# A change to a kernel

A Trainium2 kernel in raw Bass. Each change is traced through the code before it is run; then its result is given, and at the end why.

## The inputs

The reference program's inputs, by name, type and shape:

~~~text
x: float32 [1250, 768]
src: int32 [40000]
dst: int32 [40000]
edge_type_3: int32 [40000]
node_type_3: int32 [1250]
L0_gnn_node_emb: float32 [3, 128]
L0_gnn_w_rel1: float32 [3, 896, 896]
L0_gnn_w_root1: float32 [896, 896]
L0_gnn_b1: float32 [896]
L0_gnn_w_rel2: float32 [3, 896, 768]
L0_gnn_w_root2: float32 [896, 768]
L0_gnn_b2: float32 [768]
L0_gnn_w_rel3: float32 [3, 768, 768]
L0_gnn_w_root3: float32 [768, 768]
L0_gnn_b3: float32 [768]
L0_ffn_router_w: float32 [768, 8]
L0_ffn_wi: float32 [8, 768, 384]
L0_ffn_wo: float32 [8, 384, 768]
L1_gnn_W: float32 [768, 768]
L1_gnn_b: float32 [768]
L1_ffn_norm1_w: float32 [768]
L1_ffn_norm1_b: float32 [768]
L1_ffn_qkv_w: float32 [2304, 768]
L1_ffn_qkv_b: float32 [2304]
L1_ffn_proj_w: float32 [768, 768]
L1_ffn_proj_b: float32 [768]
L1_ffn_norm2_w: float32 [768]
L1_ffn_norm2_b: float32 [768]
L1_ffn_w_gate: float32 [768, 8]
L1_ffn_W1: float32 [8, 768, 384]
L1_ffn_b1: float32 [8, 384]
L1_ffn_W2: float32 [8, 384, 768]
L1_ffn_b2: float32 [8, 768]
~~~

## The kernel

This version passes the check below. Parts that the changes do not touch are left out, as marked.

~~~python
from contextlib import ExitStack
import concourse.bass as bass
from concourse import mybir
F32, F16 = mybir.dt.float32, mybir.dt.float16
I32, U32, U16 = mybir.dt.int32, mybir.dt.uint32, mybir.dt.uint16
ALU = mybir.AluOpType
ACT = mybir.ActivationFunctionType
AX_X = mybir.AxisListType.X
N = 1250
TP = 125
NT = N // TP
D = 768
KD = D // 128
NREL = 3
EP = 125
NBUCKET = NREL * NT
EXPERTS = 8
HID = 384
KH = HID // 128
HEADS = 12
HD = 64
QC = 2 * TP
LAYERS = ((6, 896, "1"), (7, 768, "2"), (6, 768, "3"))
WMAX = 7 * 384
TYPE_ROWS = 35
NODE_COLS = ((0, 418), (418, 416), (834, 416))
BANKS3 = ((0, 512), (512, 512), (1024, 226))
PICKS = {"m0": 1, "m1": 2}
SLOT_TILES = {tag: (n * N + 127 * EXPERTS) // 128 for tag, n in PICKS.items()}
TABLE_COLS = {tag: n + 1 for tag, n in SLOT_TILES.items()}
PACKED_OVER = 4
SPREAD = ((0, 112), (112, TP))
PARTS = 16 * len(SPREAD)
HALF = N // 2
HALVES = 2 * NBUCKET
UNIT = 3
# ... lines 37 to 42 stand in the diff
    EJ = E // EP
    UNITS = E // (UNIT * 128) + HALVES + 1
    ETILES = UNIT * UNITS
    ctx = ExitStack()
    with ctx:
        sems = {}
        def sem(name):
            if name not in sems:
                sems[name] = ctx.enter_context(nc.semaphore(name))
            return sems[name]
        def sb(name, shape, dt=F32, scope=ctx):
            return scope.enter_context(nc.sbuf_tensor(name, shape, dt))
        ident = sb("ident", [128, 128])
        bias_b = sb("bias_b", [128, 896])
        inv_cnt = sb("inv_cnt", [128, NT, NREL])
        dinv = sb("dinv", [128, NT])
        stats = sb("stats", [128, NT, 2, 6])
        meanvar = sb("meanvar", [128, NT, 2])
        rstd = sb("rstd", [128, NT])
        scaled = sb("scaled", [128, NT])
        two_rstd = sb("two_rstd", [128, NT, 2])
        minus_half = sb("minus_half", [128, NT])
        gates = sb("gates", [128, NT, EXPERTS])
        token = sb("token", [128, NT])
        ident16 = sb("ident16", [128, 128], F16)
        one_of = sb("one_of", [128, 128], F16)
        before = sb("before", [128, 128], F16)
        ones_col = sb("ones_col", [128, 2], F16)
        eye8 = sb("eye8", [128, EXPERTS])
        emb_t = sb("emb_t", [128, TYPE_ROWS])
        top_val = sb("top_val", [128, NT, 8])
        top_idx = sb("top_idx", [128, NT, 8], U32)
        top_idx_f = sb("top_idx_f", [128, NT, 8])
        logit = sb("logit", [128, NT, EXPERTS])
        row_max = sb("row_max", [128, 2, NT], F16)
        soft = sb("soft", [128, NT, EXPERTS])
        share = sb("share", [128, 4, NT])
        recip = sb("recip", [128, 2])
        router32 = sb("router32", [128, KD, EXPERTS])
        router_hi = sb("router_hi", [128, KD, EXPERTS], F16)
        router_lo = sb("router_lo", [128, KD, EXPERTS], F16)
        pidx = sb("pidx", [128, 4])
        tstart_i = sb("tstart_i", [128, HALVES + 1], I32)
        wraw = sb("wraw", [128, WMAX])
        whi = sb("whi", [128, 2, WMAX], F16)
        wlo = sb("wlo", [128, 2, WMAX], F16)
        qk_bias = sb("qk_bias", [128, 12])
        b1_cols = sb("b1_cols", [128, EXPERTS * KH])
        mt = ExitStack()
        rows_ring = sb("rows_ring", [128, 3, 2 * D], F16, mt)
        out_ring = sb("out_ring", [128, 2, D], F32, mt)
        gt_hi = sb("gt_hi", [128, KD, 128], F16, mt)
        gt_lo = sb("gt_lo", [128, KD, 128], F16, mt)
        ht_hi = sb("ht_hi", [128, KH, 128], F16, mt)
        ht_lo = sb("ht_lo", [128, KH, 128], F16, mt)
        gelu32 = sb("gelu32", [128, KH, 128], F32, mt)
        chosen = sb("chosen", [128, 2, NT, EXPERTS], F32, mt)
        chosen16 = sb("chosen16", [128, NT, EXPERTS], F16, mt)
        expert_slot = sb("expert_slot", [128, NT, EXPERTS], F32, mt)
        picked_slot = sb("picked_slot", [128, NT, EXPERTS], F32, mt)
        token_slot = sb("token_slot", [128, 2, NT], F32, mt)
        token_slot_i = sb("token_slot_i", [128, 3, 2, NT], I32, mt)
        token_addr_f = sb("token_addr_f", [128, 2, NT], F32, mt)
        token_addr = sb("token_addr", [128, 2, NT], U32, mt)
        records = sb("records", [128, 2, NT, 4], F32, mt)
        expert_tiles_f = sb("expert_tiles_f", [128, EXPERTS], F32, mt)
        expert_tiles_i = sb("expert_tiles_i", [128, EXPERTS], I32, mt)
        expert_start = sb("expert_start", [128, EXPERTS + 1], F32, mt)
        expert_start_i = sb("expert_start_i", [128, EXPERTS + 1], I32, mt)
        expert_slot0 = sb("expert_slot0", [128, EXPERTS], F32, mt)
        table = sb("table", [128, TABLE_COLS["m1"], 4], F32, mt)
        gather_row = sb("gather_row", [128, TABLE_COLS["m1"]], U32, mt)
        scatter_row = sb("scatter_row", [128, TABLE_COLS["m1"]], U32, mt)
        slot_gate = sb("slot_gate", [128, TABLE_COLS["m1"]], F32, mt)
        mt.close()
        yb = ExitStack()
        second_back = sb("second_back", [128, NT, D], F32, yb)
        yb.close()
        hT_hi = sb("hT_hi", [128, 7, N], F16)
        hT_lo = sb("hT_lo", [128, 7, N], F16)
        hT_hi_flat, hT_lo_flat = (t[:, :, :].rearrange("p k n -> p (k n)") for t in (hT_hi, hT_lo))
        acc = sb("acc", [128, NT, 896])
# ... lines 125 to 132 stand in the diff
        y = ExitStack()
        y_hi = sb("y_hi", [128, NT, 448], F16, y)
        y_lo = sb("y_lo", [128, NT, 448], F16, y)
        edge = ExitStack()
        pad_records = [sb(f"pad_records{i}", [128, cols, 4], F32, edge) for i, cols in enumerate(TABLE_COLS.values())]
        lane_f = sb("lane_f", [128, EJ], F32, edge)
        tile_f = sb("tile_f", [128, EJ], F32, edge)
        dst1 = sb("dst1", [128, EJ], F32, edge)
        src1 = sb("src1", [128, EJ], F32, edge)
        perm_tile = sb("perm_tile", [128, PERM_RING, ETILES + 1], F16, edge)
        perm_dst = sb("perm_dst", [128, PERM_RING, 128], F16, edge)
        perm_src = sb("perm_src", [128, PERM_RING, 128], F16, edge)
        early = ExitStack()
        early_rows = [[sb(f"early_{q}{r}", [128, NT, 448], F16, early) for q in ("hi", "lo")] for r in range(NREL - 1)]
        raw = ExitStack()
        type_raw = sb("type_raw", [128, NREL, 896], F32, raw)
        raw.close()
        early_rows.append([sb(f"early_{q}2", [128, NT, 448], F16, early) for q in ("hi", "lo")])
        early_hi, early_lo = ([e[q] for e in early_rows] for q in range(2))
        early.close()
        e_src = sb("e_src", [128, EJ], I32, edge)
        e_dst = sb("e_dst", [128, EJ], I32, edge)
        e_typ = sb("e_typ", [128, EJ], I32, edge)
        src_tile = sb("src_tile", [128, 2, EJ], I32, edge)
        src_loc = sb("src_loc", [128, EJ], F32, edge)
        kind = sb("kind", [128, EJ], F32, edge)
        second_half = sb("second_half", [128, EJ], F32, edge)
        bucket = sb("bucket", [128, EJ], F16, edge)
        mask = sb("mask", [128, HALVES, EJ], F16, edge)
        pick_col = sb("pick_col", [128, 184], F16, edge)
        pick_row = sb("pick_row", [128, 64], F16, edge)
        earlier = sb("earlier", [128, 128], F16, edge)
        cum = sb("cum", [128, EJ + 1], F32, edge)
        col_i = sb("col_i", [128, EJ], I32, edge)
        col16 = sb("col16", [128, EJ], F16, edge)
        tiles_i = sb("tiles_i", [128, 2], I32, edge)
        tiles_f = sb("tiles_f", [128, 1], F32, edge)
        tiles16 = sb("tiles16", [128, 2], F16, edge)
        first_slot = sb("first_slot", [128, 1], F32, edge)
        slot = sb("slot", [128, 2, EJ], F32, edge)
        slot_i = sb("slot_i", [128, EJ], I32, edge)
        lane_i = sb("lane_i", [128, EJ], I32, edge)
        tile_i = sb("tile_i", [128, EJ], I32, edge)
        root_raw = sb("root_raw", [128, 896], F32, edge)
        edge.close()
        adj_all = sb("adj", [128, NBUCKET * N + 4], F16, y)
        adj = adj_all[:, 0:NBUCKET * N].rearrange("p (b n) -> p b n", n=N)
        y.close()
        e0 = ExitStack()
        stage = sb("stage", [128, 2, D], F32, e0)
        again = sb("again", [128, 2, D], F32, e0)
        ln_w = sb("ln_w", [128, D], F32, e0)
        ln_b = sb("ln_b", [128, D], F32, e0)
        e1 = ExitStack()
        packed_rows = sb("packed_rows", [128, 3, 2, D], F16, e1)
        w2_raw = sb("w2_raw", [128, KH * D], F32, e1)
        w2_hi = sb("w2_hi", [128, 2, KH * D], F16, e1)
        w2_lo = sb("w2_lo", [128, 2, KH * D], F16, e1)
        gate_t = sb("gate_t", [EXPERTS, N], F32, e1)
        b2_rows = sb("b2_rows", [EXPERTS, D], F32, e1)
        e1.close()
        e2 = ExitStack()
        first_back = sb("first_back", [128, NT, D], F32, e2)
        gcn_stage = sb("gcn_stage", [128, 2, D], F32, e2)
        e2.close()
        e0.close()
        gc = ExitStack()
        rows_hi = sb("rows_hi", [128, NT, D], F16, gc)
        rows_lo = sb("rows_lo", [128, NT, D], F16, gc)
        v0_hi = sb("v0_hi", [128, KD * 384], F16, gc)
        v0_lo = sb("v0_lo", [128, KD * 384], F16, gc)
        n1_stage = sb("n1_stage", [128, 2, D], F32, gc)
        gc.close()
        n1 = ExitStack()
        sb("below_n1", [128, 59072], mybir.dt.uint8, n1)
        n1_w = sb("n1_w", [128, D], F32, n1)
        n1_b = sb("n1_b", [128, D], F32, n1)
        n1.close()
        at = ExitStack()
        v_parts = sb("v_parts", [128, NT, HEADS, 129], F16, at)
        q_a = sb("q_a", [128, 2, N], F16, at)
        k_a = sb("k_a", [128, 2, N], F16, at)
        q_b = sb("q_b", [128, 2, N], F16, at)
        k_b = sb("k_b", [128, 2, N], F16, at)
        p32 = sb("p32", [128, 4, 2 * QC], F32, at)
        p_hi = sb("p_hi", [128, 2, NT, QC + 6], F16, at)
        p_lo = sb("p_lo", [128, 2, NT, QC + 6], F16, at)
        o_pair = sb("o_pair", [128, NT, 128], F32, at)
        ot_hi = sb("ot_hi", [128, N], F16, at)
        ot_lo = sb("ot_lo", [128, N], F16, at)
        at.close()
        ps = ctx.enter_context(nc.psum_tensor("ps", [128, 8, 512], F32))
        x3_dram = nc.dram_tensor("x3_dram", [N, D], F32, kind="Internal").ap()
        early_dram = nc.dram_tensor("early_products", [2 * NREL, 2, TP, NT * 448], F16, kind="Internal").ap()
        rows_dram = nc.dram_tensor("token_rows", [N, 2 * D], F16, kind="Internal").ap()
        table_dram, moe_dram = {}, {}
        for tag, cols_ in TABLE_COLS.items():
            table_dram[tag] = nc.dram_tensor(f"table_{tag}", [128 * cols_, 4], F32, kind="Internal").ap()
            moe_dram[tag] = nc.dram_tensor(f"moe_{tag}", [N + 128 * cols_, D], F32, kind="Internal").ap()
        pieces = []
        def piece(src, k, cols, done, value):
            pieces.append((src, k, cols, done, value))
            return len(pieces) - 1
        steps = []
        for L, (K, O, nm) in enumerate(LAYERS):
            Oc = O // 2
            order = [(c, r) for c in range(2) for r in (None, 0, 1, 2)]
            if L == 0:
                order.sort(key=lambda s: s[1] is not None)
            for n, (c, r) in enumerate(order):
                w = a[f"root{nm}"] if r is None else a[f"rel{nm}"][r]
                v = w[0:128 * K, :].rearrange("(k p) n -> p k n", p=128)[:, :, c * Oc:(c + 1) * Oc]
                steps.append((L, c, r, piece(v, K, Oc, "y_full", NT * (8 * L + n + 1))))
        gcn_pieces = [piece(a["gcn_w"].rearrange("(k p) n -> p k n", p=128)[:, :, c * 384:(c + 1) * 384],
# ... lines 247 to 262 left out
        def row(reg3, i, lo, hi, parts=TP):
            return reg3[:parts, bass.ds(i, 1), lo:hi].rearrange("p o n -> p (o n)")
        def cols(t2, start, n, parts=128):
            return t2[:parts, bass.ds(start, n)]
# ... lines 267 to 269 left out
        def all_rows(v, c0=0, c1=None):
            v = v.rearrange("(o d) -> o d", o=1)
            return lambda lo, hi: v[:, c0:c1].broadcast_to([hi - lo, v[:, c0:c1].shape[1]])
# ... lines 273 to 373 left out
        def _(pool):
            pool.iota(pidx[:, 0:1], [[0, 1]], base=0, channel_multiplier=1,
                      allow_small_or_imprecise_dtypes=True).then_inc(sem("iota_ready"), 1)
            pool.iota(iota_n[:, :], [[1, N]], base=0, channel_multiplier=0,
# ... lines 378 to 429 left out
            def move_rows(tag):
                pool.wait_ge(sem("padded"), 32)
                pool.wait_ge(sem("records"), nth(tag))
                for c in range(PICKS[tag]):
                    for m in range(NT):
                        pool.indirect_dma_start(table_dram[tag][:, :],
                                                bass.IndirectOffsetOnAxis(ap=token_addr[:TP, c, m:m + 1], axis=0),
# ... lines 437 to 440 left out
                pool.nop().then_inc(sem(f"{tag}_out_free"), 2)
                def gather(t):
# ... lines 443 to 446 left out
                    pool.indirect_dma_start(rows_ring[:, t % 3, :], None, rows_dram[:, :],
                                            bass.IndirectOffsetOnAxis(ap=gather_row[:, t:t + 1], axis=0)
# ... lines 449 to 451 left out
                for t in range(SLOT_TILES[tag]):
                    if t + 2 < TABLE_COLS[tag]:
                        gather(t + 2)
                    if t:
                        pool.wait_ge(sem(f"{tag}_scattered"), 16 * t)
                        pool.nop().then_inc(sem(f"{tag}_out_free"), 1)
                    pool.wait_ge(sem(f"{tag}_o_left"), t + 2)
                    pool.wait_ge(sem(f"{tag}_o_right"), t + 2)
                    rows_of_tile = bass.IndirectOffsetOnAxis(ap=scatter_row[:, t:t + 1], axis=0)
# ... lines 461 to 486 left out
        def _(act):
# ... lines 488 to 519 left out
            def relational(L, when="late"):
                K, O, nm = LAYERS[L]
                Oc = O // 2
                for n, c, r, g, product, aggregation, stored in parts_of(L, when):
# ... lines 524 to 542 left out
                    if product:
# ... lines 544 to 548 left out
                        if stored:
                            if n + 1 == FIRST_LATE:
                                for q in range(2):
                                    act.wait_ge(sem(f"early_out{q}"), 2 * EARLY_STORES)
                                act.nop().then_inc(sem("adj_free"), 4)
# ... lines 554 to 566 left out
                act.wait_ge(sem("type_full"), n + 1)
                act.activation(type_part(n), ps[0:TYPE_ROWS, type_bank(n), 0:448], ACT.Copy).then_inc(sem("type_high"), 1)
# ... lines 569 to 581 left out
            def adjacency(first, last):
                with act.Fori(first, last) as bq:
                    for q in range(4):
                        act.wait_ge(sem("adj_full"), 4 * bq + q + 1)
                        act.activation(row(adj, 2 * bq + q // 2, HALF * (q % 2), HALF * (q % 2 + 1)),
                                       ps[:TP, 2 * q:2 * q + 2, :].rearrange("p a b -> p (a b)")[:, :HALF],
# ... lines 588 to 614 left out
            def experts(tag):
# ... lines 616 to 620 left out
                def tile(x, t, nxt=lambda *parts: None):
# ... lines 622 to 636 left out
                    act.activation(row(out_ring, t % 2, 0, 384, 128), ps[:, 4, 0:384], ACT.Copy,
                                   scale=slot_gate[:, bass.ds(t, 1)]).then_inc(sem(f"{tag}_o_left"), 1)
# ... lines 639 to 651 left out
                act.nop().then_inc(sem(f"{tag}_o_left"), SLOT_TILES[tag])
# ... lines 653 to 670 left out
            for k in range(KD):
                act.wait_ge(sem("z_full"), 18 * NT + k + 1)
                for q, (c0, w) in enumerate(NODE_COLS):
                    ins = act.activation(hT_hi[:, k, c0:c0 + w], ps[:, 3 * (k % 2) + q, 0:w], ACT.Copy)
# ... lines 675 to 684 left out
            for c in range(2):
                with act.Fori(0, NT // 2) as i:
                    for u in range(2):
                        m = 2 * i + u
                        act.wait_ge(sem("v_biased"), NT * c + m + 1)
                        act.activation(v_parts[:TP, bass.ds(m, 1), 6 * c:6 * c + 6, 0:HD].rearrange("p o h d -> p (o h) d"),
# ... lines 691 to 694 left out
            act.nop().then_inc(sem("exp_done"), 5)
            def queries_keys(j, jobs):
                for n in jobs:
                    which, c = QK_JOBS[n]
                    c0, w = NODE_COLS[c]
# ... lines 700 to 705 left out
                    for hh in range(2):
                        P0 = slice(64 * hh, 64 * hh + 64)
                        p, b = ps[P0, (job - 1) % 2, 0:w], qk_bias[P0, 6 * which + j:6 * which + j + 1]
                        act.activation((q_a, k_a)[which][0:64, hh, c0:c0 + w], p, ACT.Identity, bias=b)
                        act.activation(p32[0:64, 2 * (job % 2) + hh, 0:w], p, ACT.Identity, bias=b).then_inc(sem("qk_moved"), 1)
            queries_keys(0, range(6))
            for j in range(HEADS // 2):
# ... lines 713 to 734 left out
                for t, (c0, w) in enumerate(((0, 500), (500, 500), (1000, 250))):
# ... lines 736 to 738 left out
                    act.activation(ot_hi[:, c0:c0 + w], ps[:, 5 + t, 0:w], ACT.Copy).then_inc(sem("ot_high"), 1)
# ... lines 740 to 759 left out
        def _(dve):
# ... lines 761 to 774 left out
            then(dve.tensor_scalar(ident[:, :], iota_n[:, :128], pidx[:, 0:1], None, ALU.is_equal))
            dve.memset(one_of[:, :], 1.0)
            dve.tensor_scalar(ident16[:, :], iota_n[:, :128], pidx[:, 0:1], None, ALU.is_equal)
            dve.tensor_scalar(pick_col[:, :], iota_n[:, :184], 60.0, None, ALU.is_equal)
            then(dve.tensor_scalar(before[:, :], iota_n[:, :128], pidx[:, 0:1], None, ALU.is_gt))
            dve.scalar_tensor_tensor(pick_col[:, :], iota_n[:, :184], 124.0, pick_col[:, :], ALU.is_equal, ALU.add)
# ... lines 781 to 784 left out
            dve.tensor_scalar(second_half[:EP, :], e_dst[:EP, :], float(HALF), None, ALU.is_ge)
# ... lines 786 to 789 left out
            for b in range(HALVES):
                dve.tensor_scalar(mask[:EP, b, :], bucket[:EP, :], float(b), None, ALU.is_equal).then_inc(sem("masks"), 1)
# ... lines 792 to 798 left out
            then(dve.tensor_scalar(tiles_f[:124, :], tiles_i[:124, 1:2], float(UNIT - 1), 683.0, ALU.add, ALU.mult))
# ... lines 800 to 803 left out
            then(dve.tensor_scalar(first_slot[:124, :], ps[:124, 3, 0:1], 128.0 * UNIT, None, ALU.mult))
# ... lines 805 to 815 left out
            def slots_of_edges():
# ... lines 817 to 822 left out
                dve.nop().then_inc(sem("slots_ready"), 1)
            def permute(j, k):
                dve.wait_ge(sem("perm_free"), j + 1)
                lane = cols(lane_f, j, 1, EP)
                dve.tensor_scalar(perm_tile[:EP, k, 0:ETILES], iota_n[:EP, :ETILES], cols(tile_f, j, 1, EP), None, ALU.is_equal)
                dve.tensor_scalar(perm_dst[:EP, k, :], iota_n[:EP, :128], lane, cols(dst1, j, 1, EP), ALU.is_equal, ALU.mult)
                dve.tensor_scalar(perm_src[:EP, k, :], iota_n[:EP, :128], lane, cols(src1, j, 1, EP), ALU.is_equal, ALU.mult
                                  ).then_inc(sem("perm_ready"), 1)
# ... lines 831 to 888 left out
            dve.tensor_scalar(onehot_rows, type_rows.rearrange("p (n m) -> p m n", m=NT), pidx[0:TYPE_ROWS, 1:2], None,
                              ALU.is_equal).then_inc(sem("types_ready"), 1)
            def types_low(n):
                dve.wait_ge(sem("type_high"), n + 1)
# ... lines 893 to 910 left out
            def relational(L, when="late"):
# ... lines 912 to 914 left out
                for n, c, r, g, product, aggregation, stored in parts_of(L, when):
                    c0, c1 = c * Oc, (c + 1) * Oc
                    y_hi_, y_lo_ = (early_hi[r], early_lo[r]) if stored else (y_hi, y_lo)
                    def left(m):
                        if r is None:
                            dve.wait_ge(sem("y_full"), NT * (8 * L + n) + m + 1)
                            dve.tensor_tensor(row(acc, m, c0, c1), ps[:TP, m % 2, 0:Oc], bias_b[:TP, c0:c1], ALU.add
                                              ).then_inc(sem("y_free"), 1)
                        else:
                            dve.wait_ge(sem("y_high"), NT * (6 * L + 3 * c + r) + m + 1)
                            dve.tensor_tensor(row(y_lo_, m, 0, Oc), ps[:TP, m % 2, 0:Oc], row(y_hi_, m, 0, Oc), ALU.subtract
                                              ).then_inc(sem("y_free"), 1)
                    if when == "early":
                        for m in range(NT):
                            if n:
                                for j in early_columns(n, m):
                                    permute(j, j % PERM_RING)
                            left(m)
                            if 2 <= m < 2 + KD and n + 1 < FIRST_LATE:
                                weights_low(n + 1, m - 2)
                            if n == 1 and m >= 4:
                                types_low(m - 2)
                            if n == 0:
                                for b in range(6 * m, 6 * m + 6):
                                    select(b)
                        if n == 0:
                            slots_of_edges()
                    elif L and n == 0:
                        for m in range(NT + 1):
                            if m < NT:
                                low_parts(f"t{L}", m, K, True)
                            if m:
                                left(m - 1)
                    elif product:
                        with dve.Fori(0, NT // 2) as i:
                            for u in range(2):
                                m = 2 * i + u
                                if r is None:
                                    dve.wait_ge(sem("y_full"), NT * (8 * L + n) + m + 1)
                                    dve.tensor_tensor(row(acc, m, c0, c1), ps[:TP, u, 0:Oc], bias_b[:TP, c0:c1], ALU.add
                                                      ).then_inc(sem("y_free"), 1)
                                else:
                                    dve.wait_ge(sem("y_high"), NT * (6 * L + 3 * c + r) + m + 1)
                                    dve.tensor_tensor(row(y_lo_, m, 0, Oc), ps[:TP, u, 0:Oc], row(y_hi_, m, 0, Oc), ALU.subtract
                                                      ).then_inc(sem("y_free"), 1)
                    if aggregation:
                        z = 3 * c + r
                        dve.wait_ge(sem("y_free"), 2 + NT * (8 * L + n + 1))
                        dve.wait_ge(sem("z_free"), 2 + NT * (6 * L + z))
                        with dve.Fori(0, NT // 2) as i:
                            for u in range(2):
                                m = 2 * i + u
                                dve.wait_ge(sem("z_full"), NT * (6 * L + z) + m + 1)
                                dve.scalar_tensor_tensor(row(acc, m, c0, c1), ps[:TP, 2 + u, 0:Oc],
                                                         row(inv_cnt, m, r, r + 1), row(acc, m, c0, c1),
                                                         ALU.mult, ALU.add).then_inc(sem("z_free"), 1)
                if when == "late":
                    dve.wait_ge(sem("z_free"), 2 + 6 * NT * (L + 1))
            dve.nop().then_inc(sem("y_free"), 2)
            dve.nop().then_inc(sem("z_free"), 2)
            relational(0, "early")
            dve.wait_ge(sem("perm_free"), PERM_RING + EJ)
            for q in range(2):
                ins = dve.tensor_scalar(sorted_f[:, q, :], ps[:, 2 + q, 0:ETILES], -1.0, None, ALU.add)
# ... lines 979 to 987 stand in the diff
                for q in range(GROUP):
                    hi = dve.value_load(tstart_i[0:1, bass.ds(GROUP * bg + q + 1, 1)], min_val=1, max_val=UNITS)
                    with dve.Fori(lo, hi) as t:
                        for u in range(UNIT):
                            onehots(t, u, HALF * (q % 2))
                    lo = hi
            dve.wait_ge(sem("adj_full"), HALVES)
            dve.memset(adj_all[:, NBUCKET * N:], 0.0)
            then(dve.memset(ones_col[:, :], 1.0))
            dve.nop().then_inc(sem("ones_ready"), 1)
            dve.wait_ge(sem("counts"), 1)
            cnt = ps[:TP, 7, 0:NBUCKET].rearrange("p (m r) -> p m r", r=NREL)
            then(dve.tensor_scalar(inv_cnt[:TP, :, :], cnt, 1.0, None, ALU.max))
            then(dve.reciprocal(inv_cnt[:TP, :, :], inv_cnt[:TP, :, :]))
            then(dve.scalar_tensor_tensor(inv_cnt[:TP, :, :], cnt, 1.0, inv_cnt[:TP, :, :], ALU.min, ALU.mult))
            then(dve.tensor_reduce(dinv[:TP, :], cnt, AX_X, ALU.add))
            dve.tensor_scalar(dinv[:TP, :], dinv[:TP, :], 1.0, None, ALU.add).then_inc(sem("variance"), 1)
            relational(0)
            for L in (1, 2):
                relational(L)
            for m in range(NT):
                dve.wait_ge(sem(f"res_in{m // 5}"), PARTS)
                dve.scalar_tensor_tensor(acc[:TP, m, 0:D], acc[:TP, m, 0:D], 0.0, second_back[:TP, m, :], ALU.max, ALU.add
                                         ).then_inc(sem("res_sum"), 1)
            dve.wait_ge(sem("res_sum"), NT)
            def logits_in(tag):
                dve.wait_ge(sem("logits"), NT * nth(tag))
                then(dve.tensor_copy(logit[:TP, :, :], ps[:TP, 3, 0:NT * EXPERTS].rearrange("p (m e) -> p m e", e=EXPERTS)))
                for m in range(NT):
                    ins = dve.max(top_val[:TP, m, :], logit[:TP, m, :])
                then(ins)
                for m in range(NT):
                    ins = dve.max_index(top_idx[:TP, m, :], top_val[:TP, m, :], logit[:TP, m, :])
                then(ins)
                then(dve.tensor_copy(top_idx_f[:TP, :, :], top_idx[:TP, :, :]))
            def router_parts(tag, name, value):
                dve.wait_ge(sem(name), value)
                then(dve.tensor_copy(router_hi[:, :, :], router32[:, :, :]))
                dve.tensor_tensor(router_lo[:, :, :], router32[:, :, :], router_hi[:, :, :], ALU.subtract
                                  ).then_inc(sem("router"), 1)
            def slots(tag):
                picks = PICKS[tag]
                for c in range(picks):
                    for m in range(NT):
                        ins = dve.tensor_scalar(chosen[:TP, c, m, :], eye8[:TP, :], top_idx_f[:TP, m, c:c + 1], None,
                                                ALU.is_equal)
                then(ins)
                if picks == 1:
                    signal(dve.tensor_copy(chosen16[:TP, :, :], chosen[:TP, 0, :, :]), "chosen", nth(tag))
                else:
                    signal(dve.tensor_tensor(chosen16[:TP, :, :], chosen[:TP, 0, :, :], chosen[:TP, 1, :, :], ALU.add),
                           "chosen", nth(tag))
                dve.wait_ge(sem("ranked"), nth(tag))
                then(dve.tensor_scalar(expert_tiles_f[:, :], ps[:, 3, 0:EXPERTS], 127.0, None, ALU.add))
                then(dve.tensor_copy(expert_tiles_i[:, :], expert_tiles_f[:, :]))
                then(dve.tensor_scalar(expert_tiles_i[:, :], expert_tiles_i[:, :], 7, None, ALU.arith_shift_right))
                dve.tensor_scalar(expert_tiles_f[:, :], expert_tiles_i[:, :], 1.0, None, ALU.max)
                then(dve.memset(expert_start[:, 0:1], 0.0))
                for x in range(EXPERTS):
                    then(dve.tensor_tensor(expert_start[:, x + 1:x + 2], expert_start[:, x:x + 1],
                                           expert_tiles_f[:, x:x + 1], ALU.add))
                dve.tensor_copy(expert_start_i[:, :], expert_start[:, :])
                then(dve.tensor_scalar(expert_slot0[:, :], expert_start[:, 0:EXPERTS], 128.0, None, ALU.mult))
                for m in range(NT):
# ... lines 1052 to 1071 left out
                dve.nop().then_inc(sem("records"), 1)
# ... lines 1073 to 1085 left out
            def experts(tag):
# ... lines 1087 to 1091 left out
                dve.nop().then_inc(sem(f"{tag}_table"), 1)
                dve.nop().then_inc(sem(f"{tag}_o_left"), 1)
                dve.nop().then_inc(sem(f"{tag}_o_right"), 1)
                tokens_low(tag, 0)
                def tile(t, nxt=lambda *parts: None):
# ... lines 1097 to 1111 left out
                    dve.tensor_scalar(row(out_ring, t % 2, 384, D, 128), ps[:, 5, 0:384], slot_gate[:, bass.ds(t, 1)],
# ... lines 1113 to 1126 left out
                dve.nop().then_inc(sem(f"{tag}_o_right"), SLOT_TILES[tag])
# ... lines 1128 to 1175 left out
            for k in range(KD):
                dve.wait_ge(sem("sums_high"), k + 1)
                for q, (c0, w) in enumerate(NODE_COLS):
                    ins = dve.tensor_tensor(hT_lo[:, k, c0:c0 + w], ps[:, 3 * (k % 2) + q, 0:w], hT_hi[:, k, c0:c0 + w],
# ... lines 1180 to 1204 left out
            for m in range(NT + 2):
                if m < NT:
                    gcn_row(m)
                if m == NT - 1:
                    dve.nop().then_inc(sem("v_low"), 2)
# ... lines 1210 to 1214 left out
            for c in range(2):
                with dve.Fori(0, NT // 2) as i:
                    for u in range(2):
# ... lines 1218 to 1224 left out
                        vp = lambda lo, hi: v_parts[:TP, bass.ds(m, 1), 6 * c:6 * c + 6, lo:hi].rearrange("p o h d -> p (o h) d")
                        dve.tensor_tensor(vp(HD + 1, 129), v32.rearrange("p (h d) -> p h d", d=HD), vp(0, HD), ALU.subtract
                                          ).then_inc(sem("v_low"), 1)
                if c == 0:
# ... lines 1229 to 1235 left out
                    dve.nop().then_inc(sem("p_low"), 2)
                    dve.nop().then_inc(sem("o_free"), 2)
                    dve.nop().then_inc(sem("pr_free"), 4)
                    dve.nop().then_inc(sem("max_free"), 2)
# ... lines 1240 to 1244 left out
            def queries_keys(j, n):
                which, c = QK_JOBS[n]
                c0, w = NODE_COLS[c]
                dve.wait_ge(sem("qk_moved"), 2 * (6 * j + n + 1))
                hi = (q_a, k_a)[which]
                lo = q_b[0:64, :, c0:c0 + w] if which == 0 else k_a[64:128, :, c0:c0 + w]
                dup = q_a[64:128, :, c0:c0 + w] if which == 0 else k_b[0:64, :, c0:c0 + w]
                dve.tensor_copy(dup, hi[0:64, :, c0:c0 + w])
                at = 2 * ((6 * j + n + 1) % 2)
                dve.tensor_tensor(lo, p32[0:64, at:at + 2, 0:w], hi[0:64, :, c0:c0 + w], ALU.subtract
# ... lines 1255 to 1282 left out
            for j in range(HEADS // 2):
# ... lines 1284 to 1316 left out
                for t, (c0, w) in enumerate(((0, 500), (500, 500), (1000, 250))):
                    dve.wait_ge(sem("ot_high"), 3 * j + t + 1)
                    dve.tensor_tensor(ot_lo[:, c0:c0 + w], ps[:, 5 + t, 0:w], ot_hi[:, c0:c0 + w], ALU.subtract
# ... lines 1320 to 1338 left out
            for m in range(NT):
                dve.tensor_scalar(gates[:TP, m, :], eye8[:TP, :], top_idx_f[:TP, m, 0:1], share[:TP, 2, m:m + 1],
                                  ALU.is_equal, ALU.mult)
                ins = dve.tensor_scalar(soft[:TP, m, :], eye8[:TP, :], top_idx_f[:TP, m, 1:2], share[:TP, 3, m:m + 1],
                                        ALU.is_equal, ALU.mult)
# ... lines 1344 to 1359 left out
        def _(pe):
# ... lines 1361 to 1378 left out
                pe.wait_ge(sem("perm_ready"), j + 1)
# ... lines 1380 to 1441 left out
                          ).then_inc(sem("type_full"), 1)
            def first_product(L, g):
                K, O, nm = LAYERS[L]
                def product(m):
                    w = weights(g)
                    pe.wait_ge(sem("y_free"), NT * 8 * L + m + 1)
                    node_rows(K, m, w, ps[:TP, m % 2, 0:O // 2]).then_inc(sem("y_full"), 1)
                def ready(m):
                    pe.wait_ge(sem("z_free"), 2 + 6 * NT * L - NT + m + 1)
                transposed(f"t{L}", K, from_acc, ready, product=product)
            def relational(L, when="late"):
                K, O, nm = LAYERS[L]
                Oc = O // 2
                for n, c, r, g, product, aggregation, stored in parts_of(L, when):
                    if L and n == 0:
                        first_product(L, g)
                        continue
                    if product:
                        w = weights(g)
                    if when == "early":
                        for m in range(NT):
                            pe.wait_ge(sem("y_free"), NT * n + m + 1)
                            if n == 0:
                                pe.wait_ge(sem("types_ready"), 3)
                            node_rows(K, m, w, ps[:TP, m % 2, 0:Oc], n).then_inc(sem("y_full"), 1)
                            if n == 1 and 3 <= m < 9:
                                types(m - 1)
                            if n == 0:
                                for b in range(6 * m, 6 * m + 6):
                                    rank(b)
                            else:
                                for j in early_columns(n, m):
                                    permute(j, j % PERM_RING)
                        continue
                    with pe.Fori(0, NT // 2) if product else ExitStack() as i:
                        for u in range(2 if product else 0):
                            m = 2 * i + u
                            pe.wait_ge(sem("y_free"), NT * (8 * L + n) + m + 1)
                            node_rows(K, m, w, ps[:TP, u, 0:Oc]).then_inc(sem("y_full"), 1)
                    if not aggregation:
                        continue
                    z = 3 * c + r
                    ys_hi, ys_lo = y_hi, y_lo
                    if stored:
                        ys_hi, ys_lo = early_back_rows(z)
                        pe.wait_ge(sem(f"early_back{z % 2}"), EARLY_STORES * (z // 2 + 1))
                    else:
                        pe.wait_ge(sem("y_free"), NT * (8 * L + n + 1))
                    with pe.Fori(0, NT // 2) as i:
                        for u in range(2):
                            m = 2 * i + u
                            pe.wait_ge(sem("z_free"), NT * (6 * L + z) + m + 1)
                            for s in range(NT):
                                if not stored and s >= NT - 2:
                                    pe.wait_ge(sem("y_free"), 2 + NT * (8 * L + n) + s + 1)
                                x = cols(adj[:, NT * r + s, :], m * TP, TP, TP)
                                pe.matmul(ps[:TP, 2 + u, 0:Oc], x, ys_hi[:TP, s, 0:Oc], start=(s == 0), stop=False)
                                ins = pe.matmul(ps[:TP, 2 + u, 0:Oc], x, ys_lo[:TP, s, 0:Oc], start=False, stop=(s == NT - 1))
                            ins.then_inc(sem("z_full"), 1)
            def from_acc(m, k):
                return acc[:TP, m, 128 * k:128 * (k + 1)]
            def normalized(m):
                pe.wait_ge(sem("h0_ready"), m + 1)
            pe.nop().then_inc(sem("perm_free"), PERM_RING)
            for n in range(2):
                types(n)
# ... lines 1508 to 1514 stand in the diff
                for b in range(GROUP):
                    q = b % 4
                    hi = pe.value_load(tstart_i[0:1, bass.ds(GROUP * bg + b + 1, 1)], min_val=1, max_val=UNITS)
                    pe.wait_ge(sem("adj_free"), GROUP * bg + b + 1)
                    for c, (c0, w) in enumerate(BANKS2):
                        pe.matmul(ps[:TP, 2 * q + c, :w], zeros[:, :TP], zeros[:, :w], start=True, stop=False,
                                  skip_group_check=True)
                    with pe.Fori(lo, hi) as t:
# ... lines 1523 to 1529 stand in the diff
                        ins = pe.matmul(ps[:TP, 2 * q + c, 0:1], zeros[:, :TP], zeros[:, 0:1], start=False, stop=True,
                                        skip_group_check=True)
                    ins.then_inc(sem("adj_full"), 1)
                    lo = hi
            pe.wait_ge(sem("adj_free"), 4 + HALVES)
            pe.wait_ge(sem("ones_ready"), 1)
            for m in range(NT):
                for r in range(NREL):
                    for s in range(NT):
                        c0 = (NT * r + s) * N + m * TP
                        ins = pe.matmul(ps[:, 7, m * NREL + r:m * NREL + r + 1], adj_all[:TP, c0:c0 + 128],
                                        ones_col[:TP, 0:1], start=(s == 0), stop=(s == NT - 1))
            ins.then_inc(sem("counts"), 1)
            relational(0)
            for L in (1, 2):
                relational(L)
            def staged(tag, router=None):
                def ready(m):
                    pe.wait_ge(sem("staged"), staged_before(tag) + m + 1)
                if router:
                    pe.wait_ge(sem("router"), nth(router))
                transposed(tag, KD, lambda m, k: stage[:TP, m % 2, 128 * k:128 * (k + 1)], ready, router)
            def ranks(tag):
                pe.wait_ge(sem("chosen"), nth(tag))
                flat = chosen16[:TP, :, :].rearrange("p m e -> p (m e)")
                pe.matmul(ps[:TP, 2, 0:NT * EXPERTS], before[:TP, 0:TP], flat, start=True, stop=False)
                for d in range(1, NT):
                    pe.matmul(ps[:TP, 2, d * EXPERTS:NT * EXPERTS], one_of[:TP, 0:TP], flat[:, 0:(NT - d) * EXPERTS],
                              start=False, stop=(d == NT - 1))
                for m in range(NT):
                    ins = pe.matmul(ps[:, 3, 0:EXPERTS], one_of[:TP, :], chosen16[:TP, m, :], start=(m == 0), stop=(m == NT - 1))
                ins.then_inc(sem("ranked"), 1)
            def turn_tokens(tag, t):
                pe.wait_ge(sem(f"{tag}_gathered"), 16 * (t + 1))
                for k in range(2 * KD):
                    lhs = row(rows_ring, t % 3, 128 * k, 128 * (k + 1), 128)
                    q = k % KD
                    ins = pe.matmul(ps[:, 2 * (k // KD) + q // 4, (q % 4) * 128:(q % 4 + 1) * 128], lhs, ident16[:, :], start=True, stop=True)
                ins.then_inc(sem(f"{tag}_turned"), 1)
            def experts(tag):
                turn_tokens(tag, 0)
                for x in range(EXPERTS):
                    w1h, w1l = (w[:, x % 2, 0:KD * HID].rearrange("p (k n) -> p k n", k=KD) for w in (whi, wlo))
                    w2h, w2l = (w[:, x % 2, :].rearrange("p (k n) -> p k n", k=KH) for w in (w2_hi, w2_lo))
                    lo = pe.value_load(expert_start_i[0:1, x:x + 1], min_val=0, max_val=SLOT_TILES[tag])
                    hi = pe.value_load(expert_start_i[0:1, x + 1:x + 2], min_val=1, max_val=SLOT_TILES[tag])
                    pe.wait_ge(sem("w1_split"), 3 * (block_of(tag) + x + 1))
                    pe.wait_ge(sem("w2_split"), 3 * (block_of(tag) + x + 1))
                    with pe.Fori(lo, hi) as t:
                        pe.wait_ge(sem(f"{tag}_tokens_high"), t + 1)
                        pe.wait_ge(sem(f"{tag}_tokens_low"), t + 1)
                        for hc in range(KH):
                            f = slice(128 * hc, 128 * hc + 128)
                            if hc == 2:
                                pe.wait_ge(sem(f"{tag}_h_low"), KH * t + 1)
                            for k in range(KD):
                                p = ps[:, 6 + hc % 2, 0:128]
                                pe.matmul(p, w1h[:, k, f], gt_hi[:, k, :], start=(k == 0), stop=False)
                                pe.matmul(p, w1h[:, k, f], gt_lo[:, k, :], start=False, stop=False)
                                ins = pe.matmul(p, w1l[:, k, f], gt_hi[:, k, :], start=False, stop=(k == KD - 1))
                            ins.then_inc(sem(f"{tag}_h_full"), 1)
                        turn_tokens(tag, t + 1)
                        pe.wait_ge(sem(f"{tag}_h_low"), KH * (t + 1))
                        pe.wait_ge(sem(f"{tag}_o_left"), t + 1)
# ... lines 1594 to 1602 left out
                pe.nop().then_inc(sem(f"{tag}_turned"), TABLE_COLS[tag])
# ... lines 1604 to 1607 left out
            def source_sums(k, s):
                pe.wait_ge(sem("y_free"), 2 + 24 * NT + s + 1)
                for x in (rows_hi, rows_lo):
                    for q, (c0, w) in enumerate(NODE_COLS):
                        ins = pe.matmul(ps[:, 3 * (k % 2) + q, 0:w], x[:TP, s, 128 * k:128 * (k + 1)],
                                        adj[:TP, 2 * NT + s, c0:c0 + w], start=(s == 0 and x is rows_hi),
# ... lines 1614 to 1659 left out
            pe.nop().then_inc(sem("pv_full"), 4)
            pe.wait_ge(sem("v_low"), 2 + 2 * NT)
            def queries_keys(j, n):
                wh, wl = weights(qk_pieces[j])
                which, c = QK_JOBS[n]
                c0, w = NODE_COLS[c]
# ... lines 1666 to 1672 left out
                for k in range(KD):
                    pe.matmul(p, wh[:, k, f], hT_hi[:, k, c0:c0 + w], start=(k == 0), stop=False)
                    pe.matmul(p, wh[:, k, f], hT_lo[:, k, c0:c0 + w], start=False, stop=False)
                    ins = pe.matmul(p, wl[:, k, f], hT_hi[:, k, c0:c0 + w], start=False, stop=(k == KD - 1))
                ins.then_inc(sem("qk_full"), 1)
            def maxima(j, tiles):
                for i in tiles:
# ... lines 1680 to 1682 left out
                    for c, (c0, w) in enumerate(BANKS3):
                        ins = pe.matmul(ps[:TP, max_bank(i) + c, :w], q_a[:, h2, t * TP:(t + 1) * TP],
                                        k_a[:, h2, c0:c0 + w], start=True, stop=True)
# ... lines 1686 to 1705 left out
            for j in range(HEADS // 2):
# ... lines 1707 to 1714 left out
                def scores(qc, h2):
                    n = 10 * j + 2 * qc + h2
                    for kp in range(5):
                        pe.wait_ge(sem("exp_done"), 5 * n + kp + 1)
                        for e in range(2):
                            kt = 2 * kp + e
                            p = ps[:TP, kp, QC * e:QC * (e + 1)]
                            pe.matmul(p, k_a[:, h2, kt * TP:(kt + 1) * TP], q_a[:, h2, bass.ds(qc * QC, QC)],
                                      start=True, stop=False)
                            ins = pe.matmul(p, k_b[0:96, h2, kt * TP:(kt + 1) * TP], q_b[0:96, h2, bass.ds(qc * QC, QC)],
# ... lines 1725 to 1814 left out
~~~

## The check

Each version is built for the chip and then run in the instruction-level simulator with its race detector on. The run must end, and the outputs must be finite and agree with the reference within bounds. A version can fail by a data race, a semaphore race, a deadlock, NaN or inf, wrong values, a read of memory that it has not written, or a refusal by the build. The simulator fills memory that was never written with NaN and refuses most reads of bytes that still belong to an earlier tile.

## Change 1, to the kernel above

~~~diff
--- before.py
+++ after.py
@@ -37,6 +37,7 @@
 PERM = 5
 PERM_RING = 7
 GROUP = 20
+SETS = 2
 BANKS2 = ((0, 512), (512, HALF - 512))
 def build(nc, a, out):
     E = a["src"].shape[0]
@@ -125,8 +126,8 @@
         onehot = ExitStack()
         iota_n = sb("iota_n", [128, N], F16, onehot)
         sorted_f = sb("sorted_f", [128, 2, ETILES], F32, onehot)
-        oh_dst = sb("oh_dst", [128, UNIT, HALF + 1], F16, onehot)
-        oh_src = sb("oh_src", [128, UNIT, TP + 1], F16, onehot)
+        oh_dst = sb("oh_dst", [128, SETS * UNIT, HALF + 1], F16, onehot)
+        oh_src = sb("oh_src", [128, SETS * UNIT, TP + 1], F16, onehot)
         zeros = sb("zeros", [128, 512], F16, onehot)
         type_rel = sb("type_rel", [64, 2 * NREL, 448], F16, onehot)
         onehot.close()
@@ -979,9 +980,10 @@
             then(ins)
             def onehots(t, u, c0):
                 e = UNIT * t + u
+                k = bass.ds(t % SETS * UNIT + u, 1)
                 dve.wait_ge(sem("onehot_free"), e + 1)
-                dve.tensor_scalar(oh_src[:, u, 0:TP], iota_n[:, :TP], sorted_f[:, 1, bass.ds(e, 1)], None, ALU.is_equal)
-                dve.tensor_scalar(oh_dst[:, u, 0:HALF], iota_n[:, c0:c0 + HALF], sorted_f[:, 0, bass.ds(e, 1)],
+                dve.tensor_scalar(oh_src[:, k, 0:TP], iota_n[:, :TP], sorted_f[:, 1, bass.ds(e, 1)], None, ALU.is_equal)
+                dve.tensor_scalar(oh_dst[:, k, 0:HALF], iota_n[:, c0:c0 + HALF], sorted_f[:, 0, bass.ds(e, 1)],
                                   None, ALU.is_equal).then_inc(sem("onehot_ready"), 1)
             with dve.Fori(0, HALVES // GROUP) as bg:
                 lo = dve.value_load(tstart_i[0:1, bass.ds(GROUP * bg, 1)], min_val=0, max_val=UNITS - 1)
@@ -1508,7 +1510,7 @@
             transposed("t0", KD, from_acc, normalized)
             relational(0, "early")
             pe.wait_ge(sem("y_free"), 2 + 8 * NT)
-            pe.nop().then_inc(sem("onehot_free"), UNIT)
+            pe.nop().then_inc(sem("onehot_free"), SETS * UNIT)
             pe.wait_ge(sem("starts_ready"), 1)
             with pe.Fori(0, HALVES // GROUP) as bg:
                 lo = pe.value_load(tstart_i[0:1, bass.ds(GROUP * bg, 1)], min_val=0, max_val=UNITS - 1)
@@ -1523,7 +1525,8 @@
                         for v in range(UNIT):
                             pe.wait_ge(sem("onehot_ready"), UNIT * t + v + 1)
                             for c, (c0, w) in enumerate(BANKS2):
-                                ins = pe.matmul(ps[:TP, 2 * q + c, :w], oh_src[:, v, 0:TP], oh_dst[:, v, c0:c0 + w],
+                                k = bass.ds(t % SETS * UNIT + v, 1)
+                                ins = pe.matmul(ps[:TP, 2 * q + c, :w], oh_src[:, k, 0:TP], oh_dst[:, k, c0:c0 + w],
                                                 start=False, stop=False, skip_group_check=True)
                             ins.then_inc(sem("onehot_free"), 1)
                     for c in range(2):
~~~

### Trace

1. The diff, hunk by hunk.
   - Hunk 1 adds `SETS = 2`.
   - Hunk 2 widens `oh_dst` and `oh_src` from 3 to 6 slots inside the scope `onehot`, which also moves `zeros` and `type_rel`.
   - Hunk 3 makes DVE write slot `t % SETS * UNIT + u` through `bass.ds(..., 1)`; the wait on `onehot_free` and the increment of `onehot_ready` stay.
   - Hunk 4 makes PE's initial credit on `onehot_free` 6 instead of 3.
   - Hunk 5 makes PE read slot `t % SETS * UNIT + v` of both buffers.

2. Ring arithmetic. DVE waits `onehot_free >= e + 1` with `e = 3t + u`.
   - With a credit of 6, e = 0..5 pass at once, into slots 0, 1, 2 (t=0) and 3, 4, 5 (t=1).
   - At t=2, u=0, e=6 needs 7. That is the increment attached to PE's last matmul of e=0, and the slot is (2%2)*3+0 = 0, the one e=0 used.
   - Middle trip t=51, u=2: e=155, slot 3+2 = 5, needs 156, so 150 products are released, e=149 the last. That is t=49, v=2, slot 5.
   - Last trip t=UNITS-1 has the same distance of 6, and both engines carry t through `lo = hi`, so no bucket restarts the parity.
   The reuse distance equals the credit.

3. Full direction. PE waits `onehot_ready >= 3t + v + 1`, and the increment sits on the `oh_dst` write, the second of the pair. Does it cover `oh_src`? The two DVE writes are consecutive on one in-order queue, with the increment on the later one, and neither reads the other. PE reads the slot with the same formula. The count closes. PE's release sits on the second bank's matmul, and the Trainium skill (TensorE) states that matmuls complete in program order, so both matmuls of that slot are finished.

4. Operand legality. `oh_src[:, k, 0:TP]` now has shape [128, 1, 125] where `iota_n[:, :TP]` has [128, 125]; `oh_dst[:, k, c0:c0 + w]` gives [128, 1, w] against `ps[:TP, 2 * q + c, :w]`. Elsewhere the code flattens such a register slice, as in `row`, by `rearrange("p o n -> p (o n)")`. Element counts agree and the unit dimension adds no access. Whether the builder objects to the rank is not decided by any printed line, so this remains a possible build refusal. The partition step stays one row, and f16 starts are at even bytes: 1252 and 252 bytes per slot.

5. Space in the scope `onehot`. It closes immediately before `y = ExitStack()`, so `y_hi` begins at the same base (call it 0).
   - `y_hi` and `y_lo` take 10*448*2 = 8960 bytes each, 17920 in all; `edge` starts there.
   - `iota_n` is 2500 bytes and `zeros` 1024; `type_rel` is 6*448*2 = 5376.
   - `oh_dst` was 3*626*2 = 3756 and is now 7512; `oh_src` was 756 and is now 1512.
   - `sorted_f` is 8*ETILES. ETILES = 3*(E//384 + 61), at least 183, and at most 512, since `ps[:, 2 + q, 0:ETILES]` fits one bank row.

6. Did the old scope fit below 17920? Without `sorted_f` it is 2500+3756+756+1024+5376 = 13412, plus at most 4096 gives 17508. It fits for every legal E, before padding. Now the sum without `sorted_f` is 13412+4512 = 17924, which is already 4 bytes past. With the smallest `sorted_f`, 1464 bytes, the end is 19388; with E = 20000 as an example (ETILES = 339, 2712 bytes) it is 20636. The last tensor, `type_rel`, therefore reaches into `edge` by at least 1468 bytes, whatever E is.

7. What lies there? `pad_records` is (18+28)*16 = 736 bytes, at 17920..18656. Next come `lane_f`, `tile_f`, `dst1` and `src1`. In the E = 20000 example EJ = 160, so each takes 640 bytes: `lane_f` 18656..19296, `tile_f` 19296..19936, `dst1` 19936..20576. There `type_rel` starts at 15260, with parts of 896 bytes: part 3 at 17948, part 4 at 18844..19740, part 5 at 19740..20636. Parts 4 and 5 cover most of `lane_f`, all of `tile_f` and `dst1`, on partitions below 64.

8. Are the lifetimes disjoint? `slots_of_edges()` is called by DVE at the end of early n=0, and `permute` reads `cols(lane_f, j, 1, EP)`, `tile_f`, `dst1` and `src1` from n=1 until `perm_free` reaches `PERM_RING + EJ`. On PE, `if n == 1 and 3 <= m < 9: types(m - 1)` issues types 2..7. ACT then waits `type_full >= n + 1` and writes `type_part(n)`. The body of `type_part` is left out, but `type_rel` with 2*NREL = 6 parts matches types 2..7, used by the relation products. These writes fall inside the period when DVE still reads the slot columns.

9. Does anything order the two? Take n=1, m=7, 8 in the example. PE issues `node_rows` for m=7, then `types(6)`, and ACT writes part 4 once `type_full` is 7. DVE, after `left(7)`, goes on to `types_low(5)` and then to the permutes of m=8, which precede `left(8)` and `types_low(6)`. Only `types_low(6)` waits for `type_high >= 7`. Any m=8 permute column whose `lane_f` or `tile_f` bytes fall in part 4 is thus read with no wait against ACT's write: `tile_f` columns 0..110 do. The body of `early_columns` is left out, so the exact j is not known. Later permutes run after `types_low` and would read f16 products as slot numbers, giving zero or misplaced one-hot entries and a wrong edge order.

10. Remaining overlaps. `adj` also starts at 17920 and is written by ACT in the adjacency phase. Does it hit the widened rings? `zeros` ends at 15260 in the example and at 16644 for ETILES = 512, so `iota_n`, the rings and `zeros` stay below it. Only `type_rel` crosses, and its last printed use is in the early products. `pad_records` is also crossed; the waits of its DMA are among the left-out lines.

11. Weighing. The six-slot ring is correctly counted, but its 4512 extra bytes push `type_rel` over live edge arrays. The forecast is a race between ACT's (or DVE's) `type_rel` traffic and unordered accesses to the edge columns, with wrong edges or NaN behind it if the race were passed. A build refusal over the unit dimension of step 4 ranks second, as only possible.

Verdict before the run: it fails with a data race (chance of passing: 9 in 100).

### Result

The version failed with a data race.

~~~text
RaceCondition: Single-core race (core 0)
WRITE(type_rel) without proper synchronization with prior op READ(lane_f) which is DVE instruction #333, but this WRITE is only synchronized with DVE instructions through #327.
Prior Instruction I-5909 : DVE TensorScalarPtr out=[dt.float16@perm_src_set+512:[[896, 125], [1, 128]]] in=[dt.float16@iota_n_set:[[1250, 125], [1, 128]], dt.float32@lane_f_set+25:[[320, 125], [1, 1]], dt.float32@src1_set+25:[[320, 125], [1, 1]]] op0=AluOpType.is_equal reverse0=False op1=AluOpType.mult reverse1=False apply_transpose=False is_tensor_scalar_addr=False is_scalar_tensor_tensor=False is_tensor_tensor_scan=False negate_second_output=False  update:S[perm_ready]++1
Current Instruction I-1262 : ACT Activation wait:S[type_full]>=5 out=[dt.float16@type_rel_set+896:[[2688, 35], [1, 448]]] in=[dt.float32@ps_set+3072:[[4096, 35], [1, 448]], 0, 1, 0] func=ActivationFunctionType.Copy  update:S[type_high]++1
~~~

## Trying a fix

Steps 6 to 8 found it: ACT's `type_rel+896`, part 2 behind `type_full` >= 5, lies on `lane_f+25`, read by DVE #333, ordered only through #327. A repair must end `type_rel` below 17920; `sorted_f` and `oh_src`, needed only after the early products, fit above `adj`.

~~~diff
--- before.py
+++ after.py
@@ -126,7 +126,5 @@
         onehot = ExitStack()
         iota_n = sb("iota_n", [128, N], F16, onehot)
-        sorted_f = sb("sorted_f", [128, 2, ETILES], F32, onehot)
         oh_dst = sb("oh_dst", [128, SETS * UNIT, HALF + 1], F16, onehot)
-        oh_src = sb("oh_src", [128, SETS * UNIT, TP + 1], F16, onehot)
         zeros = sb("zeros", [128, 512], F16, onehot)
         type_rel = sb("type_rel", [64, 2 * NREL, 448], F16, onehot)
@@ -179,4 +177,6 @@
         adj_all = sb("adj", [128, NBUCKET * N + 4], F16, y)
         adj = adj_all[:, 0:NBUCKET * N].rearrange("p (b n) -> p b n", n=N)
+        sorted_f = sb("sorted_f", [128, 2, ETILES], F32, y)
+        oh_src = sb("oh_src", [128, SETS * UNIT, TP + 1], F16, y)
         y.close()
         e0 = ExitStack()
~~~

The scope `onehot` shrinks to 16412 bytes, below `edge`. The message's row of 320 gives EJ = 320 and ETILES = 495, so the moved tensors take 5472 bytes above `adj`, over `tile_i` and `root_raw`, which are likely dead by then. Before padding, they raise the peak by 856 bytes to about 210400 of about 212,800. Unprinted uses of the overlaid bytes, allocator padding and the not yet reached six-slot ring are the remaining risks; the counts favour a pass. Chance of passing: 84 in 100.

The patched version passed the check.

The run confirms that the bytes no longer clash, that the build takes the layout and that the six-slot ring runs through; the patched version was not run on a chip. It cures the fault and keeps both rings, for 856 more bytes at the peak before padding. That `tile_i` and `root_raw` are dead by then rests on left-out lines: the passed check supports it, but no printed line shows it. "A repair must end `type_rel` below 17920": `type_rel` could also move to free bytes.

## Why change 1 failed

The rule comes from the code's `ExitStack` layout: tensors of a closed scope give their bytes to the scopes opened next, and closing a scope does not order the old use against the new.

Before the change the unpadded `onehot` scope held 2500 + 3960 + 3756 + 756 + 1024 + 5376 = 17372 bytes at ETILES = 495. It ended below the 17920 bytes of `y_hi` and `y_lo`, and that placement alone protected the edge columns.

On a chip the fault is real: the Trainium skill's architecture page calls unsynchronised access to the same memory a real hazard. Even in a lucky order, later `permute` calls would read f16 products as lanes on partitions 0 to 34.

The trace in hindsight. The forecast was right. Steps 5 to 9 decided it.

Step 7's E = 20000 was an assumed example. With the real EJ of 320 the reported clash is part 2 against `lane_f`, where step 9 had named part 4 against `tile_f`. Steps 8 and 9 rested on the left-out bodies of `type_part` and `early_columns`; the message confirms the part and shows column 25.

The build accepted the slices with the unit dimension, which settles step 4's doubt. The second overlap, `pad_records` in step 10, is gone from the patched version, whose `onehot` scope ends at 16412.

To carry over. When a buffer grows inside a scope whose bytes are reused, add up the scope and find the tensors of the later scopes that its new end reaches. Between compute instructions of two engines, each such overlap is safe only if waits or explicit drains order the conflicting uses of the shared bytes. Here the tensor pushed over the edge was `type_rel`, not the ring that grew.
